# A change to a kernel

A Trainium2 kernel in raw Bass. Each change is traced through the code before it is run; then its result is given, and at the end why.

## The inputs

The reference program's inputs, by name, type and shape:

~~~text
L0_attn_x: float32 [2, 2048, 256]
L0_attn_Wq: float32 [256, 256]
L0_attn_bq: float32 [256]
L0_attn_Wk: float32 [256, 256]
L0_attn_bk: float32 [256]
L0_attn_Wv: float32 [256, 256]
L0_attn_bv: float32 [256]
L0_attn_Wo: float32 [256, 256]
L0_attn_bo: float32 [256]
L0_ffn_w_g: float32 [256, 8]
L0_ffn_c_fc: float32 [8, 256, 1024]
L0_ffn_c_proj: float32 [8, 1024, 256]
L0_c: float32 [2, 256]
L0_wmod: float32 [256, 1536]
~~~

## The kernel

This version passes the check below. Parts that the changes do not touch are left out, as marked.

~~~python
from contextlib import ExitStack
import numpy as np
import concourse.bass as bass
from concourse import mybir
B, T, D = 2, 2048, 256
N = B * T
H, DH = 16, 16
BH = B * H
NE, HID = 8, 1024
P = 128
TT = N // P
KC = D // P
CAP = int(2 * 1.25 * N / NE)
CAP += CAP % 2
SLOTS = NE * CAP
BLK = 256
NB = CAP // BLK
assert NB * BLK == CAP
PAIRS_AT = SLOTS + BLK
EMPTY_AT = PAIRS_AT + 2 * N
XROWS = EMPTY_AT + SLOTS
RW = D + 1
EPS = 1e-5
QT = 8
UQ = QT * P
NKT = T // P
VW = 32
KS = 6 * DH
PRO = 65
PU = 33
def adaln_block(nc, x, wqk, bqk, wv, bv, wo, bo, wg, cfc, cproj, c, wmod, trig, consts, out):
    f32, bf16, i32, f32r = mybir.dt.float32, mybir.dt.bfloat16, mybir.dt.int32, mybir.dt.float32r
    ALU, ACT, AX = mybir.AluOpType, mybir.ActivationFunctionType, mybir.AxisListType
    qs = nc.dram_tensor("q_parts", [BH, 3 * DH, T], bf16, kind="Internal").ap()
    ks = nc.dram_tensor("k_parts", [BH, 3 * DH, T], bf16, kind="Internal").ap()
    os_ = nc.dram_tensor("o_heads", [2, BH, DH + 1, T], f32, kind="Internal").ap()
    linv = nc.dram_tensor("inv_sums", [BH, T], f32, kind="Internal").ap()
    xe = nc.dram_tensor("rows", [XROWS, RW], f32, kind="Internal").ap()
    ctx = ExitStack()
    with ctx:
        def sb(name, shape, dt=f32, stack=ctx):
            return stack.enter_context(nc.sbuf_tensor(name, shape, dt))
        def sem(name):
            return ctx.enter_context(nc.semaphore(name))
        xs = sb("xs", [P, TT, D])
        cst = sb("cst", [P, 330])
# ... lines 47 to 51 left out
        bc = sb("bc", [P, 4, B, D])
        GA, GB, CB, SB = range(4)
        bob = sb("bob", [P, D])
        wo_s = sb("wo_s", [P, KC, D])
        wg_s = sb("wg_s", [P, KC, NE])
        bv_s = sb("bv_s", [P, KC])
        modc = sb("modc", [P, 4, KC, B])
# ... lines 59 to 66 left out
        vall = sb("vall", [P, BH, NKT, DH + 1], stack=att)
# ... lines 68 to 70 left out
        kex = sb("kex", [KS + 3, 2, T], bf16, att)
        vst = sb("vst", [P, 2, NKT, VW], stack=att)
        pr = sb("pr", [P, 4, UQ], stack=att)
        osb = sb("osb", [P, 2 * RW], stack=att)
        zero = osb[:]
# ... lines 76 to 78 left out
        nil = sb("nil", [P, QT], stack=att)
# ... lines 80 to 90 left out
        gts = pr[:, 0, 0:2 * D].rearrange("p (a d) -> p a d", a=2)
# ... lines 92 to 94 left out
        rep = parts[:, 0, 0, :, :].rearrange("p s n -> p (s n)").bitcast(f32) \
            .rearrange("p (k b n) -> p k b n", k=KC, b=B)[:, :, :, 0:P]
        wm = stk[:].rearrange("p a n -> p (a n)").bitcast(f32)[:, 0:KC * 6 * D].rearrange("p (k n) -> p k n", k=KC)
# ... lines 98 to 103 left out
        ls = sb("ls", [P, 256], stack=epi)
        cxT = sb("cxT", [P, KC, T], stack=epi)
        lT = sb("lT", [P, KC, T], stack=epi)
# ... lines 107 to 134 left out
        base = sb("base", [P, 2, NE], stack=rt)
        first0 = sb("first0", [P, NE], stack=rt)
        onesm = sb("onesm", [P, P], stack=rt)
        rt.close()
        ps = ctx.enter_context(nc.psum_tensor("ps", [P, 8, 512], f32))
        bank = [ps[:, b, :] for b in range(8)]
        names = """c_in w_in x_in0 x_in1 x_in2 x_in3 zero_set zero_out v_one
            sil_exp sil_rep modc_mm bc_mm mod_done dch pch ach std_in std_out xn_done xT_mm hT_done
            qk_mm qk_used v_mm v_used r_done hi_done mid_in mid_done lo_in lo_done parts_out0 parts_out1 idb
            mxld0 mxld1 exld0 exld1 item mxfree nm_done nmp_done shift0 shift1
            vst_done st_mm p_done pv_mm o_done oout0 oout1
            bo_mm bo_done wo_in l_in l_rec l_out lb_in cx_in cx_pool cx_dve wog_set xb_set h2_set wo_mm x1_done xn2_done
            h2T_mm h2T_act h2T_dve lg_mm lg_out
            ex_in ex_done oh_done cum_mm idx_done slots_in wt_in wt_hi wt_done xr_in0 xr_in1 tx_mm xT_hi xT_sb
            fc_mm hh_done ht_done hl_done pj_mm y_done y_out0 y_out1 g_in0 g_in1 g_in2 g_in3 g_in4 g_in5 g_in6 g_in7 er_set tgt_done idcol w0_done yw_done comb out_done""".split()
        S = {n: sem(n) for n in names}
        block = ctx.enter_context(nc.Block())
        def turned(i, u):
            if isinstance(i, int) and 4 * i + u == 0:
                return 33
            quiet = isinstance(i, int) and 4 * i + u == 2 * BH - 1
            return v1(i, 4 * PU, PRO + PU * (u - 1) + (1 if quiet else 11))
        def v1(i, a, c_):
            return i * a + c_
        NBODY = BH // 2
        SPLIT = NBODY // B
        TB = TT // B
        ZN, ZP = PAIRS_AT // P // 2, N // B // P // 2
        GOES = ((0, H), (H, 2 * H - 2), (2 * H - 2, 2 * H))
        def chunks(go):
            h0, h1 = GOES[go]
            return [(c % KC, max(h0, 8 * c), min(h1, 8 * c + 8)) for c in range(h0 // 8, (h1 + 7) // 8)]
        FETCHED = [sum(len(chunks(j)) for j in range(go + 1)) for go in range(3)]
        @block.sync
        def _(sp):
            sp.dma_start(cT[:], c).then_inc(S["c_in"], 16)
            sp.dma_start(wm, wmod.rearrange("(k p) n -> p k n", p=P)).then_inc(S["c_in"], 16)
            sp.dma_start(cst[:], consts).then_inc(S["c_in"], 16)
            sp.dma_start(wo_s[:], wo.rearrange("(k p) n -> p k n", p=P)).then_inc(S["wo_in"], 16)
            sp.dma_start(bv_s[:], bv).then_inc(S["wo_in"], 16)
            sp.dma_start(bob[:], bo.rearrange("(a n) -> a n", a=1).broadcast_to([P, D])).then_inc(S["wo_in"], 16)
            xv = x.rearrange("b (t p) d -> p (b t) d", p=P)
            def load_x(q):
                sp.dma_start(xs[:, 8 * q:8 * q + 8, :], xv[:, 8 * q:8 * q + 8, :]).then_inc(S[f"x_in{q}"], 16)
            load_x(0)
            sp.dma_start(wqk_s[:], wqk.rearrange("(k p) s n -> p k s n", p=P)).then_inc(S["w_in"], 16)
            sp.dma_start(bqk_s[:], bqk).then_inc(S["w_in"], 16)
            sp.dma_start(wv_s[:], wv.rearrange("(k p) n -> p k n", p=P)).then_inc(S["w_in"], 16)
            sp.dma_start(trg[:], trig).then_inc(S["w_in"], 16)
            sp.dma_start(wg_s[:], wg.rearrange("(k p) n -> p k n", p=P)).then_inc(S["w_in"], 16)
            for q in range(1, 4):
                load_x(q)
            def load_stacks(qd, kd, par, head, sm):
                for dst, scr, q in ((qd, qs, True), (kd, ks, False)):
                    sp.dma_start(dst[0:48, par, :], scr[head, :, :]).then_inc(sm, 16)
                    src = scr[head, 0:32, :] if q else scr[head, 16:48, :]
                    sp.dma_start(dst[48:80, par, :], src).then_inc(sm, 16)
                    src = scr[head, 0:16, :] if q else scr[head, 32:48, :]
                    sp.dma_start(dst[80:96, par, :], src).then_inc(sm, 16)
            def shift(par, half, count):
                sp.wait_ge(S["mxfree"], count)
                dst = qex[KS:KS + 3, par, UQ * half:UQ * half + UQ].rearrange("r (t q) -> r t q", t=QT)
                sp.dma_start(dst, nms[:, half, :]).then_inc(S[f"shift{half}"], 16)
            zv = xe[0:PAIRS_AT, :].rearrange("(p r) d -> p (r d)", p=P)
            zp = xe[PAIRS_AT + N:PAIRS_AT + N + N // B, :].rearrange("(p r) d -> p (r d)", p=P)
            for g in range(8):
# ... lines 201 to 209 left out
                if g == 0:
                    sp.wait_ge(S["zero_set"], 1)
                for z in range(ZN * g // 8, ZN * (g + 1) // 8):
                    sp.dma_start(zv[:, 2 * RW * z:2 * RW * z + 2 * RW], zero).then_inc(S["zero_out"], 16)
                for z in range(ZP * g // 8, ZP * (g + 1) // 8):
                    sp.dma_start(zp[:, 2 * RW * z:2 * RW * z + 2 * RW], zero).then_inc(S["zero_out"], 16)
                if g == 3:
                    for par in range(2):
# ... lines 218 to 224 left out
            def body(i, last):
                for n in range(2):
# ... lines 227 to 236 left out
                    for half in range(2):
                        sp.wait_ge(S["o_done"], v1(i, 4, 2 * n + half + 1))
                        for g in range(4):
                            q0 = UQ * half + 512 * (g % 2)
                            sp.dma_start(os_[g // 2, head, :, q0:q0 + 512],
                                         osb[32 * g:32 * g + DH + 1, 0:512]).then_inc(S[f"oout{half}"], 16)
                        if half == 0 and not final:
                            shift(1 - n, 0, turned(i, 2 * n + 2))
            with sp.Fori(0, NBODY - 1) as i:
                body(i, False)
            body(NBODY - 1, True)
            w1v = cfc.rearrange("e (k p) n -> e p k n", p=P)
            w2v = cproj.rearrange("e (k p) n -> e p k n", p=P)
            def load_weights(e):
                sp.dma_start(stg[:, 0, :].rearrange("p (k n) -> p k n", k=KC), w1v[e]).then_inc(S["wt_in"], 16)
                sp.dma_start(stg[:, 1, :].rearrange("p (k n) -> p k n", n=D), w2v[e]).then_inc(S["wt_in"], 16)
            sp.wait_ge(S["o_done"], 2 * BH)
            load_weights(0)
            sp.wait_ge(S["wt_done"], 2)
            load_weights(1)
            sp.wait_ge(S["slots_in"], 2 * TT * 16)
            def load_rows(par, blk):
                sp.dma_start(xr[:, par], xe.rearrange("(g t p) d -> g p t d", p=P, t=2)[blk]) \
                    .then_inc(S[f"xr_in{par}"], 16)
            load_rows(0, 0)
            load_rows(1, 1)
            def moe_body(i, last):
                for n in range(2 * NB):
                    if not (last and n >= 2 * NB - 2):
                        sp.wait_ge(S["tx_mm"], v1(i, 2 * NB, n + 1))
                        sp.wait_ge(S["tgt_done"], v1(i, 2 * NB, n + 1))
                        load_rows(n % 2, i * (2 * NB) + (n + 2))
                    if n == 2 and not last:
                        sp.wait_ge(S["wt_done"], v1(i, 4, 4))
                        load_weights(i * 2 + 2)
                    if n == NB + 2 and not last:
                        sp.wait_ge(S["wt_done"], v1(i, 4, 6))
                        load_weights(i * 2 + 3)
# ... lines 275 to 288 left out
            sp.wait_ge(S["out_done"], 16 * (TT // 4))
            sp.wait_ge(S["zero_out"], 16 * (ZN + ZP))
        @block.vector
        def _(dve):
            V = nc.vector
            chain = [0]
            def link(ins):
                chain[0] += 1
                ins.then_inc(S["dch"], 1)
                dve.wait_ge(S["dch"], chain[0])
            def stats_of(n0, n1):
                for t in range(n0, n1):
                    last = V.bn_stats(stats[:, t, :], xs[:, t, :])
                link(last)
                for t in range(n0, n1):
                    last = V.bn_aggr(mv[:, t, :], stats[:, t, :])
                link(last)
            def norm_std(k, n0, n1):
                V.tensor_scalar(std[:, n0:n1], mv[:, n0:n1, 1], EPS, None, ALU.add).then_inc(S["std_in"], 1)
                dve.wait_ge(S["std_out"], k)
                link(V.reciprocal(rstd[:, n0:n1], std[:, n0:n1]))
            dve.wait_ge(S["sil_exp"], 1)
            link(V.tensor_scalar(sl[:, 1], sl[:, 0], 1.0, None, ALU.add))
            link(V.reciprocal(sl[:, 2], sl[:, 1]))
            link(V.tensor_tensor(sl[:, 0], cT[:], sl[:, 2], ALU.mult))
            V.tensor_copy(rep, sl[:, 0].unsqueeze(3).broadcast_to([P, KC, B, P])).then_inc(S["sil_rep"], 1)
            V.memset(zero, 0.0).then_inc(S["zero_set"], 1)
            V.memset(nil[:], 0.0).then_inc(S["v_one"], 1)
            V.memset(vst[:], 0.0).then_inc(S["v_one"], 1)
            V.memset(vall[:, :, :, DH:DH + 1], 1.0).then_inc(S["v_one"], 1)
            V.memset(kex[KS:KS + 3, :, :], 1.0).then_inc(S["v_one"], 1)
            dve.wait_ge(S["c_in"], 48)
            V.tensor_copy(identb[:], ident).then_inc(S["idb"], 1)
            dve.wait_ge(S["x_in0"], 16)
            stats_of(0, 8)
            norm_std(1, 0, 8)
            dve.wait_ge(S["modc_mm"], 1)
            mc = bank[0][:, 0:16].rearrange("p (j k b) -> p j k b", j=4, k=KC)
            V.tensor_copy(modc[:, 0:4:2], mc[:, 0:4:2])
            link(V.tensor_scalar(modc[:, 1:4:2], mc[:, 1:4:2], 1.0, None, ALU.add))
            for j in (GA, GB):
                dve.wait_ge(S["bc_mm"], j + 1)
                for b in range(B):
                    g = bank[1 + j][:, D * b:D * b + D]
                    V.tensor_scalar(gts[:, 0], g, 0.0, 2.0, ALU.is_ge, ALU.mult)
                    link(V.tensor_scalar(gts[:, 1], g, -1.0, 0.25, ALU.mult, ALU.max))
                    link(V.tensor_tensor(gts[:, 1], g, gts[:, 1], ALU.max))
                    link(V.scalar_tensor_tensor(bc[:, j, b], gts[:, 0], -1.0, gts[:, 1], ALU.add, ALU.mult))
            dve.wait_ge(S["bc_mm"], CB + 1)
            V.tensor_scalar(bc[:, CB], bank[1 + CB].rearrange("p (b n) -> p b n", b=B), 1.0, None, ALU.add)
            dve.wait_ge(S["bc_mm"], SB + 1)
            V.tensor_copy(bc[:, SB], bank[1 + SB].rearrange("p (b n) -> p b n", b=B)).then_inc(S["mod_done"], 1)
            dve.wait_ge(S["wo_in"], 48)
            V.tensor_copy(rep[:, :, 0, :], bv_s[:].unsqueeze(2).broadcast_to([P, KC, P])).then_inc(S["bo_done"], 1)
            dve.wait_ge(S["bo_mm"], 1)
            V.tensor_tensor(bob[:], bank[5][:, 0:D], bob[:], ALU.add).then_inc(S["bo_done"], 1)
            def normed(g):
                if g >= 2:
                    dve.wait_ge(S["xT_mm"], 2 * (g - 1))
                for t in range(4):
                    n = 4 * g + t
                    V.tensor_scalar(xn[:, g % 2, t, :], xs[:, n, :], mv[:, n, 0:1], rstd[:, n:n + 1],
                                    ALU.subtract, ALU.mult).then_inc(S["xn_done"], 1)
            normed(0)
            dve.wait_ge(S["w_in"], 80)
            for g in range(8):
                if g in (1, 3, 5):
                    q = (g + 1) // 2
                    dve.wait_ge(S[f"x_in{q}"], 16)
                    stats_of(8 * q, 8 * q + 8)
                    norm_std(1 + q, 8 * q, 8 * q + 8)
# ... lines 360 to 378 left out
            def reduce_item(i, c_, q, kq, par, first_of_unit, units_before):
                dve.wait_ge(S["item"], v1(i, 4 * PU, c_ + 1))
                if first_of_unit and (units_before is not None):
                    dve.wait_ge(S["nm_done"], units_before)
                V.reduce_max(mxp[:, par, q, kq:kq + 1], bank[4 + c_ % 3], AX.X).then_inc(S["mxfree"], 1)
            def unit_max(i, c_, par, count):
                dve.wait_ge(S["mxfree"], v1(i, 4 * PU, c_ + 1))
                V.tensor_reduce(nm[:, par, :], mxp[:, par], AX.X, ALU.max, negate=True).then_inc(S["nm_done"], 1)
            for k in range(32):
                reduce_item(0, k, k // 4, k % 4, 0, False, None)
# ... lines 389 to 393 left out
            def att_body(i, last):
                for u in range(4):
                    base = PRO + PU * u
                    quiet = last and u >= 2
                    for k in range(32):
# ... lines 399 to 402 left out
                        if k == 10 and not (last and u == 3):
# ... lines 404 to 408 left out
                            dve.wait_ge(S[f"shift{par}"], v1(i, 32, 16 * heads)) \
                                if (heads or not isinstance(i, int)) else None
                            V.tensor_copy(nms[:, par, :], src).then_inc(S["mxfree"], 1)
                        if not quiet:
                            c_ = base + k + (k >= 10)
# ... lines 414 to 420 left out
            def inv_sums(go):
                rows = slice(0, 8 * (GOES[go][1] - GOES[go][0]))
                dve.wait_ge(S["l_in"], 32 * (go + 1))
                V.reciprocal(ls[rows, :], ls[rows, :]).then_inc(S["l_rec"], 1)
# ... lines 425 to 465 left out
            def over_e(a):
                shape = list(a.shape) + [NE]
                return a.unsqueeze(len(a.shape)).broadcast_to(shape)
            def over_t(a):
                return a.unsqueeze(1).broadcast_to([P, TB, NE])
            def pick(b, k, src):
                link(V.tensor_reduce(m12[:, 0, b], src, AX.X, ALU.max))
                link(V.tensor_tensor(lw2[:, b], src, over_e(m12[:, 0, b]), ALU.is_equal))
                link(V.tensor_tensor(lw2[:, b], lw2[:, b], over_t(iota_m8), ALU.mult))
                link(V.tensor_reduce(rk[:, 0, k, :], lw2[:, b], AX.X, ALU.min))
                return V.tensor_tensor(oh[:, b, k], over_t(iota_m8), over_e(rk[:, 0, k, :]), ALU.is_equal)
            def flat(a):
                return a.rearrange("p t e -> p (t e)")
# ... lines 479 to 521 left out
            V.tensor_tensor(cxT[rows, c_, :], cxT[rows, c_, :], lT[rows, c_, :], ALU.mult).then_inc(S["cx_dve"], 1)
# ... lines 523 to 549 left out
            def low_weights(i, e):
                for j, w in enumerate((w1p, w2p)):
                    hi, lo = (w[c_][:, e % 2].rearrange("p k n -> p (k n)") for c_ in range(2))
                    dve.wait_ge(S["wt_hi"], v1(i, 4, 2 * e + j + 1))
                    V.tensor_tensor(lo, stg[:, j, :], hi.bitcast(f32), ALU.subtract).then_inc(S["wt_done"], 1)
# ... lines 555 to 557 left out
            def low_parts(i, n):
                for hf in range(2):
                    dve.wait_ge(S["ht_done"], v1(i, 4 * NB, 2 * n + hf + 1))
                    V.tensor_tensor(hdp[1][:, n % 2, 4 * hf:4 * hf + 4, :], hd[:, hf],
                                    hdp[0][:, n % 2, 4 * hf:4 * hf + 4, :].bitcast(f32), ALU.subtract) \
                        .then_inc(S["hl_done"], 1)
            def targets(i, n):
                first = isinstance(i, int) and i * 2 * NB + n < 2
                dve.wait_ge(S[f"xr_in{n % 2}"], v1(i, 16 * NB, 16 * (n // 2 + 1)))
                if not first:
                    dve.wait_ge(S[f"y_out{n % 2}"], v1(i, 32 * NB, 32 * (n // 2)))
                row = xr[:, n % 2, :, D]
                V.scalar_tensor_tensor(er[:, 0], row, 0.0, slot_row, ALU.is_equal, ALU.mult).then_inc(S["er_set"], 1)
                dve.wait_ge(S["er_set"], v1(i, 4 * NB, 2 * n + 1))
                V.tensor_scalar(slot_row, slot_row, float(BLK), None, ALU.add)
                V.tensor_tensor(er[:, 1], er[:, 0], row, ALU.add).then_inc(S["er_set"], 1)
                dve.wait_ge(S["er_set"], v1(i, 4 * NB, 2 * n + 2))
                V.tensor_copy(tgt[:, n % 2], er[:, 1]).then_inc(S["tgt_done"], 1)
            def xt_out(i, n):
                targets(i, n)
                dve.wait_ge(S["tx_mm"], v1(i, 2 * NB, n + 1))
                if not (isinstance(i, int) and i * 2 * NB + n < 2):
                    dve.wait_ge(S["fc_mm"], v1(i, 4 * NB, 2 * (n - 1)))
                src = bank[6 + n % 2].rearrange("p (k s) -> p k s", k=KC)
                V.tensor_copy(xTp[0][:, n % 2], src).then_inc(S["xT_hi"], 1)
                dve.wait_ge(S["xT_hi"], v1(i, 2 * NB, n + 1))
                V.tensor_tensor(xTp[1][:, n % 2], src, xTp[0][:, n % 2].bitcast(f32), ALU.subtract) \
                    .then_inc(S["xT_sb"], 1)
            def y_out(i, n):
                for t in range(2):
                    dve.wait_ge(S["pj_mm"], v1(i, 4 * NB, 2 * n + t + 1))
                    V.tensor_copy(yb[:, n % 2, t, 0:D], bank[4 + t][:, 0:D]).then_inc(S["y_done"], 1)
            xt_out(0, 0)
            def moe_body(i, last):
                for n in range(2 * NB):
                    low_parts(i, n)
                    if not (last and n == 2 * NB - 1):
                        xt_out(i, n + 1)
                    y_out(i, n)
                    if n == 1 and not (isinstance(i, int) and i == 0):
                        low_weights(i, 1)
                    if n == NB + 1 and not last:
                        low_weights(i, 2)
# ... lines 601 to 610 left out
                link(m)
                gb = bc[:, GB, q // (TB // 4)].unsqueeze(1).broadcast_to([P, 4, D])
                V.tensor_tensor(yp[:, q, 0], yp[:, q, 1], gb, ALU.mult).then_inc(S["yw_done"], 1)
        @block.scalar
        def _(act):
            A = nc.scalar
            act.wait_ge(S["c_in"], 48)
            A.activation(sl[:, 0], cT[:], ACT.Exp, scale=-1.0).then_inc(S["sil_exp"], 1)
            def root(q):
                part = slice(8 * q, 8 * q + 8)
                act.wait_ge(S["std_in"], q + 1)
                A.activation(std[:, part], std[:, part], ACT.Sqrt).then_inc(S["std_out"], 1)
            root(0)
            def scale_h(g):
                for k in range(KC):
                    act.wait_ge(S["xT_mm"], 2 * g + k + 1)
                    if g >= 2:
                        act.wait_ge(S["v_mm"], g - 1)
                    if g == 0:
                        act.wait_ge(S["mod_done"], 1)
                    b = g // 4
                    A.activation(hT[:, g % 2, k, :], bank[k], ACT.Identity, scale=modc[:, 1, k, b:b + 1],
                                 bias=modc[:, 0, k, b:b + 1]).then_inc(S["hT_done"], 1)
            def values(m):
                act.wait_ge(S["v_mm"], m + 1)
                b, k0 = m // 4, m % 4 * 4
                if m == 0:
                    act.wait_ge(S["v_one"], 4)
                for j in range(2):
                    src = bank[6 + j].rearrange("p (t h d) -> p t h d", t=2, h=H)
                    for t in range(2):
                        A.activation(vall[:, b * H:(b + 1) * H, k0 + 2 * j + t, 0:DH], src[:, t],
                                     ACT.Copy).then_inc(S["v_used"], 1)
            def high(m):
                act.wait_ge(S["r_done"], 2 * (m + 1))
                if m >= 2:
                    act.wait_ge(S[f"parts_out{m % 2}"], 12 * 16 * (m // 2))
                if m == 0:
                    act.wait_ge(S["bo_mm"], 1)
                A.activation(parts[:, m % 2, 0], rq[:, m % 2], ACT.Copy).then_inc(S["hi_done"], 1)
            def middle(m):
                act.wait_ge(S["mid_in"], m + 1)
                A.activation(parts[:, m % 2, 1], rq[:, m % 2], ACT.Copy).then_inc(S["mid_done"], 1)
            def low(m):
                act.wait_ge(S["lo_in"], m + 1)
                A.activation(parts[:, m % 2, 2], rq[:, m % 2], ACT.Copy).then_inc(S["lo_done"], 1)
# ... lines 657 to 672 left out
            def exp_step(i, c_):
                act.wait_ge(S["st_mm"], v1(i, 64, c_ + 1))
                if not (isinstance(i, int) and i == 0 and c_ < 4):
                    act.wait_ge(S["pv_mm"], v1(i, 32, c_ // 2 - 1))
                s = c_ % 2
                A.activation(pr[:, c_ % 4, :], ps[:, 2 * s:2 * s + 2, :].rearrange("p a n -> p (a n)"), ACT.Exp,
                             scale=0.25).then_inc(S["p_done"], 1)
            def att_body(i, last, split=False):
                for u in range(4):
                    for k in range(NKT):
                        if not ((last or split) and u == 3 and k >= NKT - 2):
                            exp_step(i, NKT * u + k + 2)
                    act.wait_ge(S["pv_mm"], v1(i, 32, NKT // 2 * (u + 1)))
                    if isinstance(i, int) and i == 0 and u == 0:
                        act.wait_ge(S["zero_out"], 16 * (ZN + ZP))
                    else:
                        act.wait_ge(S[f"oout{(u + 1) % 2}"], v1(i, 128, 64 * ((u + 1) // 2)))
                    A.activation(osb[:, 0:512], bank[7], ACT.Copy).then_inc(S["o_done"], 1)
            def batch_end(b):
                n0 = TB * b
                act.wait_ge(S["std_in"], 5 + b)
                A.activation(std[:, n0:n0 + TB], std[:, n0:n0 + TB], ACT.Sqrt).then_inc(S["std_out"], 1)
                for t in range(n0, n0 + TB, 2):
                    act.wait_ge(S["h2T_mm"], t + 1)
                    if t >= 2:
                        act.wait_ge(S["lg_mm"], t - 1)
                    for k in range(KC):
                        m = A.activation(h2T[:, 0, k, :], bank[4][:, P * k:P * k + P], ACT.Identity,
                                         scale=modc[:, 3, k, b:b + 1], bias=modc[:, 2, k, b:b + 1])
                    m.then_inc(S["h2T_act"], 1)
# ... lines 703 to 715 left out
            def high_parts(i, e):
                act.wait_ge(S["wt_in"], v1(i, 64, 32 * (e + 1)))
                for j, w in enumerate((w1p, w2p)):
                    A.activation(w[0][:, e % 2].rearrange("p k n -> p (k n)"), stg[:, j, :], ACT.Copy) \
                        .then_inc(S["wt_hi"], 1)
# ... lines 721 to 724 left out
            def gelu(i, n):
                for hf in range(2):
                    act.wait_ge(S["fc_mm"], v1(i, 4 * NB, 2 * n + hf + 1))
                    if hf == 0 and not (isinstance(i, int) and i * 2 * NB + n < 2):
                        act.wait_ge(S["pj_mm"], v1(i, 4 * NB, 2 * (n - 1)))
                    src = ps[:, 2 * hf:2 * hf + 2, :].rearrange("p a n -> p (a n)")
                    A.activation(hdp[0][:, n % 2, 4 * hf:4 * hf + 4, :].rearrange("p m s -> p (m s)"), src,
                                 ACT.Gelu).then_inc(S["hh_done"], 1)
                    if not (isinstance(i, int) and i * 2 * NB + n < 1):
                        act.wait_ge(S["hl_done"], v1(i, 4 * NB, 2 * (n - 1) + hf + 1))
                    act.wait_ge(S["hh_done"], v1(i, 4 * NB, 2 * n + hf + 1))
                    A.activation(hd[:, hf].rearrange("p m s -> p (m s)"), src, ACT.Gelu).then_inc(S["ht_done"], 1)
            def moe_body(i, last):
                for n in range(2 * NB):
                    gelu(i, n)
                    if n == 0 and not (isinstance(i, int) and i == 0):
                        high_parts(i, 1)
                    if n == NB and not last:
                        high_parts(i, 2)
# ... lines 744 to 749 left out
                    act.wait_ge(S[f"g_in{t // 4}"], 32)
                y = yp[:, t // 4, 0, t % 4, :]
                A.activation(y, y, ACT.Copy, scale=pw[:, 0, t:t + 1]).then_inc(S["w0_done"], 1)
        @block.gpsimd
        def _(pool):
            G = nc.gpsimd
            for g in range(8):
                pool.wait_ge(S["hi_done"], g + 1)
                G.tensor_tensor(rq[:, g % 2], rq[:, g % 2], parts[:, g % 2, 0], ALU.subtract).then_inc(S["mid_in"], 1)
                pool.wait_ge(S["mid_done"], g + 1)
                G.tensor_tensor(rq[:, g % 2], rq[:, g % 2], parts[:, g % 2, 1], ALU.subtract).then_inc(S["lo_in"], 1)
            def split_max(i, count, par):
                if not (isinstance(i, int) and i == 0 and count <= 2):
                    pool.wait_ge(S["mxfree"], turned(i, count - 3))
                pool.wait_ge(S["nm_done"], v1(i, 4, count))
                chn = lambda ins, k: (ins.then_inc(S["pch"], 1), pool.wait_ge(S["pch"], v1(i, 16, 4 * (count - 1) + k)))
                chn(G.tensor_tensor(nmp[:, par, 0], nm[:, par], nil[:], ALU.add), 1)
                chn(G.tensor_tensor(nmr[:, par, 0], nm[:, par], nmp[:, par, 0], ALU.subtract), 2)
                chn(G.tensor_tensor(nmp[:, par, 1], nmr[:, par, 0], nil[:], ALU.add), 3)
                chn(G.tensor_tensor(nmr[:, par, 1], nmr[:, par, 0], nmp[:, par, 1], ALU.subtract), 4)
                G.tensor_tensor(nmp[:, par, 2], nmr[:, par, 1], nil[:], ALU.add).then_inc(S["nmp_done"], 1)
            def stage_values(i, n, head):
                G.tensor_copy(vst[:, n, :, 0:DH + 1], vall[:, head]).then_inc(S["vst_done"], 1)
            pool.wait_ge(S["v_used"], 32)
            pool.wait_ge(S["v_one"], 4)
            stage_values(0, 0, 0)
            split_max(0, 1, 0)
# ... lines 777 to 800 left out
                            else:
                                normalise(1, n - 1 + half)
            def load_sums(go):
                h0, h1 = GOES[go]
                for half in range(2):
                    pool.wait_ge(S[f"oout{half}"], h1 * 4 * 16)
                for half in range(2):
                    if half:
                        pool.wait_ge(S["l_in"], 32 * go + 16)
                    pool.dma_start(ls[0:8 * (h1 - h0), :], os_[half, h0:h1, DH, :],
                                   accum_op=ALU.add if half else ALU.bypass).then_inc(S["l_in"], 16)
            def scale_by_ga(b):
                pool.wait_ge(S["bo_done"], 2)
                if b:
                    pool.wait_ge(S["wo_mm"], TB)
                for k in range(KC):
                    G.tensor_tensor(wog[:, k, :], wo_s[:, k, :], bc[:, GA, b], ALU.mult).then_inc(S["wog_set"], 1)
                G.tensor_tensor(gbo[:], bob[:], bc[:, GA, b], ALU.mult).then_inc(S["wog_set"], 1)
                pool.wait_ge(S["wog_set"], 3 * b + 3)
                tiles = xs[:, TB * b:TB * b + TB, :]
                G.tensor_tensor(tiles, tiles, gbo[:].unsqueeze(1).broadcast_to([P, TB, D]), ALU.add) \
                    .then_inc(S["xb_set"], 1)
            def load_outputs(go):
                h0, h1 = GOES[go]
                pool.wait_ge(S["l_rec"], go + 1)
                pool.dma_start(linv[h0:h1, :], ls[0:8 * (h1 - h0), :]).then_inc(S["l_out"], 16)
                pool.wait_ge(S["l_out"], 16 * (go + 1))
                for k, a, b in chunks(go):
                    rows = slice(DH * (a % 8), DH * (a % 8) + DH * (b - a))
                    pool.dma_start(cxT[rows, k, :], os_[0, a:b, 0:DH, :]).then_inc(S["cx_in"], 16)
                pool.wait_ge(S["cx_in"], 16 * FETCHED[go])
                for k, a, b in chunks(go):
                    rows = slice(DH * (a % 8), DH * (a % 8) + DH * (b - a))
                    pool.dma_start(cxT[rows, k, :], os_[1, a:b, 0:DH, :], accum_op=ALU.add).then_inc(S["lb_in"], 16)
                    pool.dma_start(lT[rows, k, :], linv[a:b, :].unsqueeze(1).broadcast_to([b - a, DH, T])) \
                        .then_inc(S["lb_in"], 16)
            def normalise(go, j):
                k, a, b = chunks(go)[j]
                rows = slice(0, DH * (b - a))
                pool.wait_ge(S["lb_in"], 32 * FETCHED[go])
                for q in range(4):
                    part = slice(512 * q, 512 * q + 512)
                    G.tensor_tensor(cxT[rows, k, part], cxT[rows, k, part], lT[rows, k, part], ALU.mult) \
                        .then_inc(S["cx_pool"], 1)
            def h_rows(b):
                for q in range(4):
                    n0 = TB * b + 4 * q
                    pool.wait_ge(S["h2T_mm"], n0 + 4)
                    tiles = h2[:, n0:n0 + 4, 0:D]
                    G.tensor_tensor(tiles, tiles, bc[:, CB, b].unsqueeze(1).broadcast_to([P, 4, D]), ALU.mult) \
                        .then_inc(S["ach"], 1)
                    pool.wait_ge(S["ach"], 4 * b + q + 1)
                    G.tensor_tensor(tiles, tiles, bc[:, SB, b].unsqueeze(1).broadcast_to([P, 4, D]), ALU.add) \
                        .then_inc(S["h2_set"], 1)
            def scatter(b):
                n0 = TB * b
                pool.wait_ge(S["idx_done"], b + 1)
                pool.wait_ge(S["h2_set"], 4 * b + 4)
                pool.wait_ge(S["zero_out"], 16 * (ZN + ZP))
                for k in range(2):
                    if b or k:
# ... lines 862 to 890 left out
                pool.wait_ge(S["yw_done"], q + 1)
                tiles = xs[:, 4 * q:4 * q + 4, :]
                G.tensor_tensor(tiles, tiles, yp[:, q, 0], ALU.add).then_inc(S["comb"], 1)
        @block.tensor
        def _(pe):
            M = nc.tensor.matmul
            pe.wait_ge(S["c_in"], 48)
            pe.wait_ge(S["sil_rep"], 1)
            for j, src in enumerate((0, 1, 3, 4)):
                for f in range(KC):
                    o = bank[0][:, (j * KC + f) * B:(j * KC + f) * B + B]
                    for k in range(KC):
                        m = M(o, wm[:, k, src * D + f * P:src * D + f * P + P], sl[:, 0, k, :],
                              start=(k == 0), stop=(k == KC - 1))
            m.then_inc(S["modc_mm"], 1)
            for j, src in ((GA, 2), (GB, 5), (CB, 4), (SB, 3)):
                for b in range(B):
                    for k in range(KC):
                        m = M(bank[1 + j][:, D * b:D * b + D], rep[:, k, b, :], wm[:, k, src * D:src * D + D],
                              start=(k == 0), stop=(k == KC - 1))
                m.then_inc(S["bc_mm"], 1)
            pe.wait_ge(S["bo_done"], 1)
            for k in range(KC):
                m = M(bank[5][:, 0:D], rep[:, k, 0, :], wo_s[:, k, :], start=(k == 0), stop=(k == KC - 1))
            m.then_inc(S["bo_mm"], 1)
            pe.wait_ge(S["mod_done"], 1)
            pe.wait_ge(S["w_in"], 80)
            for g in range(8):
                pe.wait_ge(S["xn_done"], 4 * g + 4)
                if g == 0:
                    pe.wait_ge(S["bo_done"], 2)
                for k in range(KC):
                    if g >= 1:
                        pe.wait_ge(S["hT_done"], 2 * (g - 1) + k + 1)
                    for t in range(4):
                        m = nc.tensor.transpose(bank[k][:, P * t:P * t + P], xn[:, g % 2, t, P * k:P * k + P], ident)
                    m.then_inc(S["xT_mm"], 1)
                pe.wait_ge(S["hT_done"], 2 * g + 2)
                for s in range(2):
                    if g >= 1:
                        pe.wait_ge(S["qk_used"], 2 * (g - 1) + s + 1)
                    for ab in range(2):
                        for k in range(KC):
                            m = M(bank[2 + 2 * s + ab], wqk_s[:, k, 2 * s + ab, :], hT[:, g % 2, k, :],
                                  start=(k == 0), stop=(k == KC - 1))
# ... lines 936 to 943 left out
            def score(i, par, item, q, kq, free):
                if free:
                    pe.wait_ge(S["mxfree"], v1(i, 4 * PU, item - 2))
                M(bank[4 + item % 3], qmx[:, par, P * q:P * q + P], kmx[:, par, 512 * kq:512 * kq + 512],
                  start=True, stop=True).then_inc(S["item"], 1)
            def turn(i, item, par, count):
                pe.wait_ge(S["nmp_done"], v1(i, 4, count))
                pe.wait_ge(S["mxfree"], v1(i, 4 * PU, item - 2))
                nc.tensor.transpose(bank[4 + item % 3].bitcast(bf16)[0:3 * QT, 0:P],
                                    nmp[:, par].rearrange("p c t -> p (c t)"), identb[:]).then_inc(S["item"], 1)
            def scoresT(i, c_):
                n, half, k = c_ // 32 % 2, c_ // NKT % 2, c_ % NKT
                if not (isinstance(i, int) and i == 0 and c_ < 2):
                    pe.wait_ge(S["p_done"], v1(i, 64, c_ - 1))
                s = c_ % 2
                for j in range(2):
                    q0 = UQ * half + 512 * j
                    m = M(bank[2 * s + j], kex[:, n, P * k:P * k + P], qex[:, n, q0:q0 + 512], start=True, stop=True)
                m.then_inc(S["st_mm"], 1)
            def unit_ready(i, c_):
                n, half = c_ // 32 % 2, c_ // NKT % 2
                if half == 0:
                    pe.wait_ge(S[f"exld{n}"], v1(i, 96, 96 * (c_ // 64 + 1)))
                pe.wait_ge(S[f"shift{half}"], v1(i, 32, 16 * (c_ // 32 + 1)))
            def weigh(i, c_):
                n, unit, k = c_ // 32 % 2, c_ // NKT, c_ % NKT
                pe.wait_ge(S["p_done"], v1(i, 64, c_ + 2))
                if k == 0 and not (isinstance(i, int) and i == 0 and unit == 0):
                    pe.wait_ge(S["o_done"], v1(i, 4, unit))
                if k == 0 and unit % 2 == 0:
                    pe.wait_ge(S["vst_done"], v1(i, 2, n + 1))
                for g in range(4):
                    odd, q0 = g // 2, 512 * (g % 2)
                    m = M(bank[7][32 * g:32 * g + VW, :], vst[:, n, k + odd, :], pr[:, (c_ + odd) % 4, q0:q0 + 512],
                          start=(k == 0), stop=(k == NKT - 2), tile_position=(0, 32 * g))
                m.then_inc(S["pv_mm"], 1)
# ... lines 980 to 992 left out
            def count_pairs(b):
                pe.wait_ge(S["oh_done"], b + 1)
                ohf = oh[:, b].rearrange("p k t e -> p (k t e)")
                M(bank[5][:, 0:256], tri, ohf, start=True, stop=True)
                M(bank[5][:, 256:512], onesm[:], ohf, start=True, stop=True).then_inc(S["cum_mm"], 1)
# ... lines 998 to 1004 left out
                        def maxima(m):
                            if not quiet:
                                score(i, 1 - n, base + m + (m >= 10), QT * half + m // 4, m % 4, True)
# ... lines 1008 to 1025 left out
            def logits(t):
                pe.wait_ge(S["h2T_dve" if t % 2 else "h2T_act"], t // 2 + 1)
                for k in range(KC):
                    m = M(bank[6][:, NE * (t % TB):NE * (t % TB) + NE], h2T[:, t % 2, k, :], wg_s[:, k, :],
                          start=(k == 0), stop=(k == KC - 1))
                m.then_inc(S["lg_mm"], 1)
# ... lines 1032 to 1070 left out
            def turn_rows(i, n):
                pe.wait_ge(S[f"xr_in{n % 2}"], v1(i, 16 * NB, 16 * (n // 2 + 1)))
                if not (isinstance(i, int) and i * 2 * NB + n < 2):
                    pe.wait_ge(S["xT_sb"], v1(i, 2 * NB, n - 1))
                for k in range(KC):
                    for t in range(2):
                        m = nc.tensor.transpose(bank[6 + n % 2][:, BLK * k + P * t:BLK * k + P * t + P],
                                                xr[:, n % 2, t, P * k:P * k + P], ident)
                m.then_inc(S["tx_mm"], 1)
            pe.wait_ge(S["idx_done"], B)
            turn_rows(0, 0)
            PAIRS = ((0, 0), (0, 1), (1, 0))
# ... lines 1083 to 1119 left out
_ORDER = ["x", "wqk", "bqk", "wv", "bv", "wo", "bo", "wg", "cfc", "cproj", "c", "wmod", "trig", "consts"]
def kernel(L0_attn_x, L0_attn_Wq, L0_attn_bq, L0_attn_Wk, L0_attn_bk, L0_attn_Wv, L0_attn_bv, L0_attn_Wo,
# ... lines 1122 to 1129 left out
    ang = np.tile((np.arange(T, dtype=np.float32)[:, None] * inv[None]).T, (H, 1))
    consts = np.zeros((P, 330), np.float32)
# ... lines 1132 to 1147 left out
    args = [nc.dram_tensor(k, arrays[k].shape, mybir.dt.from_np(arrays[k].dtype), kind="ExternalInput").ap()
            for k in _ORDER]
    out = nc.dram_tensor("out", (B, T, D), mybir.dt.float32, kind="ExternalOutput").ap()
# ... lines 1151 to 1154 left out
~~~

## The check

Each version is built for the chip and then run in the instruction-level simulator with its race detector on. The run must end, and the outputs must be finite and agree with the reference within bounds. A version can fail by a data race, a semaphore race, a deadlock, NaN or inf, wrong values, a read of memory that it has not written, or a refusal by the build. The simulator fills memory that was never written with NaN and refuses most reads of bytes that still belong to an earlier tile.

## Change 1, to the kernel above

~~~diff
--- before.py
+++ after.py
@@ -138,8 +138,8 @@
         rt.close()
         ps = ctx.enter_context(nc.psum_tensor("ps", [P, 8, 512], f32))
         bank = [ps[:, b, :] for b in range(8)]
-        names = """c_in w_in x_in0 x_in1 x_in2 x_in3 zero_set zero_out v_one
-            sil_exp sil_rep modc_mm bc_mm mod_done dch pch ach std_in std_out xn_done xT_mm hT_done
+        names = """c_in wmod_in w_in x_in0 x_in1 x_in2 x_in3 zero_set zero_out v_one
+            sil_exp sil_rep modc_mm modc_set bc_mm mod_done dch pch ach std_in std_out xn_done xT_mm hT_done
             qk_mm qk_used v_mm v_used r_done hi_done mid_in mid_done lo_in lo_done parts_out0 parts_out1 idb
             mxld0 mxld1 exld0 exld1 item mxfree nm_done nmp_done shift0 shift1
             vst_done st_mm p_done pv_mm o_done oout0 oout1
@@ -168,8 +168,8 @@
         @block.sync
         def _(sp):
             sp.dma_start(cT[:], c).then_inc(S["c_in"], 16)
-            sp.dma_start(wm, wmod.rearrange("(k p) n -> p k n", p=P)).then_inc(S["c_in"], 16)
-            sp.dma_start(cst[:], consts).then_inc(S["c_in"], 16)
+            sp.dma_start(wm, wmod.rearrange("(k p) n -> p k n", p=P)).then_inc(S["wmod_in"], 16)
+            sp.dma_start(cst[:], consts).then_inc(S["wmod_in"], 16)
             sp.dma_start(wo_s[:], wo.rearrange("(k p) n -> p k n", p=P)).then_inc(S["wo_in"], 16)
             sp.dma_start(bv_s[:], bv).then_inc(S["wo_in"], 16)
             sp.dma_start(bob[:], bo.rearrange("(a n) -> a n", a=1).broadcast_to([P, D])).then_inc(S["wo_in"], 16)
@@ -250,7 +250,7 @@
             def load_weights(e):
                 sp.dma_start(stg[:, 0, :].rearrange("p (k n) -> p k n", k=KC), w1v[e]).then_inc(S["wt_in"], 16)
                 sp.dma_start(stg[:, 1, :].rearrange("p (k n) -> p k n", n=D), w2v[e]).then_inc(S["wt_in"], 16)
-            sp.wait_ge(S["o_done"], 2 * BH)
+            sp.wait_ge(S["cx_dve"], 1)
             load_weights(0)
             sp.wait_ge(S["wt_done"], 2)
             load_weights(1)
@@ -312,12 +312,7 @@
             link(V.reciprocal(sl[:, 2], sl[:, 1]))
             link(V.tensor_tensor(sl[:, 0], cT[:], sl[:, 2], ALU.mult))
             V.tensor_copy(rep, sl[:, 0].unsqueeze(3).broadcast_to([P, KC, B, P])).then_inc(S["sil_rep"], 1)
-            V.memset(zero, 0.0).then_inc(S["zero_set"], 1)
-            V.memset(nil[:], 0.0).then_inc(S["v_one"], 1)
-            V.memset(vst[:], 0.0).then_inc(S["v_one"], 1)
-            V.memset(vall[:, :, :, DH:DH + 1], 1.0).then_inc(S["v_one"], 1)
-            V.memset(kex[KS:KS + 3, :, :], 1.0).then_inc(S["v_one"], 1)
-            dve.wait_ge(S["c_in"], 48)
+            dve.wait_ge(S["wmod_in"], 32)
             V.tensor_copy(identb[:], ident).then_inc(S["idb"], 1)
             dve.wait_ge(S["x_in0"], 16)
             stats_of(0, 8)
@@ -325,23 +320,7 @@
             dve.wait_ge(S["modc_mm"], 1)
             mc = bank[0][:, 0:16].rearrange("p (j k b) -> p j k b", j=4, k=KC)
             V.tensor_copy(modc[:, 0:4:2], mc[:, 0:4:2])
-            link(V.tensor_scalar(modc[:, 1:4:2], mc[:, 1:4:2], 1.0, None, ALU.add))
-            for j in (GA, GB):
-                dve.wait_ge(S["bc_mm"], j + 1)
-                for b in range(B):
-                    g = bank[1 + j][:, D * b:D * b + D]
-                    V.tensor_scalar(gts[:, 0], g, 0.0, 2.0, ALU.is_ge, ALU.mult)
-                    link(V.tensor_scalar(gts[:, 1], g, -1.0, 0.25, ALU.mult, ALU.max))
-                    link(V.tensor_tensor(gts[:, 1], g, gts[:, 1], ALU.max))
-                    link(V.scalar_tensor_tensor(bc[:, j, b], gts[:, 0], -1.0, gts[:, 1], ALU.add, ALU.mult))
-            dve.wait_ge(S["bc_mm"], CB + 1)
-            V.tensor_scalar(bc[:, CB], bank[1 + CB].rearrange("p (b n) -> p b n", b=B), 1.0, None, ALU.add)
-            dve.wait_ge(S["bc_mm"], SB + 1)
-            V.tensor_copy(bc[:, SB], bank[1 + SB].rearrange("p (b n) -> p b n", b=B)).then_inc(S["mod_done"], 1)
-            dve.wait_ge(S["wo_in"], 48)
-            V.tensor_copy(rep[:, :, 0, :], bv_s[:].unsqueeze(2).broadcast_to([P, KC, P])).then_inc(S["bo_done"], 1)
-            dve.wait_ge(S["bo_mm"], 1)
-            V.tensor_tensor(bob[:], bank[5][:, 0:D], bob[:], ALU.add).then_inc(S["bo_done"], 1)
+            V.tensor_scalar(modc[:, 1:4:2], mc[:, 1:4:2], 1.0, None, ALU.add).then_inc(S["modc_set"], 1)
             def normed(g):
                 if g >= 2:
                     dve.wait_ge(S["xT_mm"], 2 * (g - 1))
@@ -350,6 +329,22 @@
                     V.tensor_scalar(xn[:, g % 2, t, :], xs[:, n, :], mv[:, n, 0:1], rstd[:, n:n + 1],
                                     ALU.subtract, ALU.mult).then_inc(S["xn_done"], 1)
             normed(0)
+            for j in (GA, GB):
+                dve.wait_ge(S["bc_mm"], j + 1)
+                for b in range(B):
+                    g = bank[4 + j][:, D * b:D * b + D]
+                    V.tensor_scalar(gts[:, 0], g, 0.0, 2.0, ALU.is_ge, ALU.mult)
+                    link(V.tensor_scalar(gts[:, 1], g, -1.0, 0.25, ALU.mult, ALU.max))
+                    link(V.tensor_tensor(gts[:, 1], g, gts[:, 1], ALU.max))
+                    link(V.scalar_tensor_tensor(bc[:, j, b], gts[:, 0], -1.0, gts[:, 1], ALU.add, ALU.mult))
+            dve.wait_ge(S["bc_mm"], CB + 1)
+            V.tensor_scalar(bc[:, CB], bank[4 + CB].rearrange("p (b n) -> p b n", b=B), 1.0, None, ALU.add)
+            dve.wait_ge(S["bc_mm"], SB + 1)
+            V.tensor_copy(bc[:, SB], bank[4 + SB].rearrange("p (b n) -> p b n", b=B)).then_inc(S["mod_done"], 1)
+            dve.wait_ge(S["wo_in"], 48)
+            V.tensor_copy(rep[:, :, 0, :], bv_s[:].unsqueeze(2).broadcast_to([P, KC, P])).then_inc(S["bo_done"], 1)
+            dve.wait_ge(S["bo_mm"], 1)
+            V.tensor_tensor(bob[:], bank[3][:, 0:D], bob[:], ALU.add).then_inc(S["bo_done"], 1)
             dve.wait_ge(S["w_in"], 80)
             for g in range(8):
                 if g in (1, 3, 5):
@@ -614,7 +609,7 @@
         @block.scalar
         def _(act):
             A = nc.scalar
-            act.wait_ge(S["c_in"], 48)
+            act.wait_ge(S["c_in"], 16)
             A.activation(sl[:, 0], cT[:], ACT.Exp, scale=-1.0).then_inc(S["sil_exp"], 1)
             def root(q):
                 part = slice(8 * q, 8 * q + 8)
@@ -627,7 +622,7 @@
                     if g >= 2:
                         act.wait_ge(S["v_mm"], g - 1)
                     if g == 0:
-                        act.wait_ge(S["mod_done"], 1)
+                        act.wait_ge(S["modc_set"], 1)
                     b = g // 4
                     A.activation(hT[:, g % 2, k, :], bank[k], ACT.Identity, scale=modc[:, 1, k, b:b + 1],
                                  bias=modc[:, 0, k, b:b + 1]).then_inc(S["hT_done"], 1)
@@ -753,6 +748,13 @@
         @block.gpsimd
         def _(pool):
             G = nc.gpsimd
+            G.memset(zero, 0.0).then_inc(S["zero_set"], 1)
+            G.memset(nil[:], 0.0).then_inc(S["v_one"], 1)
+            G.memset(vst[:], 0.0).then_inc(S["v_one"], 1)
+            G.memset(vall[:, :, :, DH:DH + 1], 1.0).then_inc(S["v_one"], 1)
+            pool.wait_ge(S["v_one"], 3)
+            G.memset(kex[KS:KS + 3, :, :], 1.0).then_inc(S["v_one"], 1)
+            pool.wait_ge(S["v_one"], 4)
             for g in range(8):
                 pool.wait_ge(S["hi_done"], g + 1)
                 G.tensor_tensor(rq[:, g % 2], rq[:, g % 2], parts[:, g % 2, 0], ALU.subtract).then_inc(S["mid_in"], 1)
@@ -804,11 +806,24 @@
                 h0, h1 = GOES[go]
                 for half in range(2):
                     pool.wait_ge(S[f"oout{half}"], h1 * 4 * 16)
-                for half in range(2):
-                    if half:
-                        pool.wait_ge(S["l_in"], 32 * go + 16)
-                    pool.dma_start(ls[0:8 * (h1 - h0), :], os_[half, h0:h1, DH, :],
-                                   accum_op=ALU.add if half else ALU.bypass).then_inc(S["l_in"], 16)
+                sums = ls[0:8 * (h1 - h0), :]
+                pool.dma_start(sums, os_[0, h0:h1, DH, :]).then_inc(S["l_in"], 16)
+                if go == 2:
+                    outputs_in(go)
+                pool.wait_ge(S["l_in"], 32 * go + 16)
+                pool.dma_start(sums, os_[1, h0:h1, DH, :], accum_op=ALU.add).then_inc(S["l_in"], 16)
+                if go == 2:
+                    outputs_add(go)
+            def rows_of(a, b):
+                return slice(DH * (a % 8), DH * (a % 8) + DH * (b - a))
+            def outputs_in(go):
+                for k, a, b in chunks(go):
+                    pool.dma_start(cxT[rows_of(a, b), k, :], os_[0, a:b, 0:DH, :]).then_inc(S["cx_in"], 16)
+            def outputs_add(go):
+                pool.wait_ge(S["cx_in"], 16 * FETCHED[go])
+                for k, a, b in chunks(go):
+                    pool.dma_start(cxT[rows_of(a, b), k, :], os_[1, a:b, 0:DH, :], accum_op=ALU.add) \
+                        .then_inc(S["lb_in"], 16)
             def scale_by_ga(b):
                 pool.wait_ge(S["bo_done"], 2)
                 if b:
@@ -825,14 +840,11 @@
                 pool.wait_ge(S["l_rec"], go + 1)
                 pool.dma_start(linv[h0:h1, :], ls[0:8 * (h1 - h0), :]).then_inc(S["l_out"], 16)
                 pool.wait_ge(S["l_out"], 16 * (go + 1))
+                if go < 2:
+                    outputs_in(go)
+                    outputs_add(go)
                 for k, a, b in chunks(go):
-                    rows = slice(DH * (a % 8), DH * (a % 8) + DH * (b - a))
-                    pool.dma_start(cxT[rows, k, :], os_[0, a:b, 0:DH, :]).then_inc(S["cx_in"], 16)
-                pool.wait_ge(S["cx_in"], 16 * FETCHED[go])
-                for k, a, b in chunks(go):
-                    rows = slice(DH * (a % 8), DH * (a % 8) + DH * (b - a))
-                    pool.dma_start(cxT[rows, k, :], os_[1, a:b, 0:DH, :], accum_op=ALU.add).then_inc(S["lb_in"], 16)
-                    pool.dma_start(lT[rows, k, :], linv[a:b, :].unsqueeze(1).broadcast_to([b - a, DH, T])) \
+                    pool.dma_start(lT[rows_of(a, b), k, :], linv[a:b, :].unsqueeze(1).broadcast_to([b - a, DH, T])) \
                         .then_inc(S["lb_in"], 16)
             def normalise(go, j):
                 k, a, b = chunks(go)[j]
@@ -894,7 +906,7 @@
         @block.tensor
         def _(pe):
             M = nc.tensor.matmul
-            pe.wait_ge(S["c_in"], 48)
+            pe.wait_ge(S["wmod_in"], 32)
             pe.wait_ge(S["sil_rep"], 1)
             for j, src in enumerate((0, 1, 3, 4)):
                 for f in range(KC):
@@ -906,19 +918,17 @@
             for j, src in ((GA, 2), (GB, 5), (CB, 4), (SB, 3)):
                 for b in range(B):
                     for k in range(KC):
-                        m = M(bank[1 + j][:, D * b:D * b + D], rep[:, k, b, :], wm[:, k, src * D:src * D + D],
+                        m = M(bank[4 + j][:, D * b:D * b + D], rep[:, k, b, :], wm[:, k, src * D:src * D + D],
                               start=(k == 0), stop=(k == KC - 1))
                 m.then_inc(S["bc_mm"], 1)
             pe.wait_ge(S["bo_done"], 1)
             for k in range(KC):
-                m = M(bank[5][:, 0:D], rep[:, k, 0, :], wo_s[:, k, :], start=(k == 0), stop=(k == KC - 1))
+                m = M(bank[3][:, 0:D], rep[:, k, 0, :], wo_s[:, k, :], start=(k == 0), stop=(k == KC - 1))
             m.then_inc(S["bo_mm"], 1)
-            pe.wait_ge(S["mod_done"], 1)
+            pe.wait_ge(S["modc_set"], 1)
             pe.wait_ge(S["w_in"], 80)
             for g in range(8):
                 pe.wait_ge(S["xn_done"], 4 * g + 4)
-                if g == 0:
-                    pe.wait_ge(S["bo_done"], 2)
                 for k in range(KC):
                     if g >= 1:
                         pe.wait_ge(S["hT_done"], 2 * (g - 1) + k + 1)
@@ -926,6 +936,8 @@
                         m = nc.tensor.transpose(bank[k][:, P * t:P * t + P], xn[:, g % 2, t, P * k:P * k + P], ident)
                     m.then_inc(S["xT_mm"], 1)
                 pe.wait_ge(S["hT_done"], 2 * g + 2)
+                if g == 0:
+                    pe.wait_ge(S["bo_done"], 2)
                 for s in range(2):
                     if g >= 1:
                         pe.wait_ge(S["qk_used"], 2 * (g - 1) + s + 1)
~~~

### Trace

1. The hunks in order:
   - Semaphore names `wmod_in` and `modc_set` are added.
   - SP: `wm` and `cst` loads count on `wmod_in`; `cT` alone stays on `c_in`.
   - SP: `load_weights(0)` waits on `cx_dve` 1, not `o_done` 64.
   - DVE: five memsets go (osb, nil, vst, vall, kex), and the `identb` copy waits on `wmod_in` 32.
   - DVE: the `modc` scalar op signals `modc_set`; the gate, CB, SB and `bob` block moves behind `normed(0)`, reading banks 4–7 and 3.
   - ACT: `c_in` 16; `scale_h` waits on `modc_set`.
   - Pool: the memsets arrive at its head.
   - Pool: `load_sums(2)` fetches `cxT` early; helpers `rows_of`, `outputs_in`, `outputs_add`; `load_outputs` reduced.
   - PE: `wmod_in` 32, banks 4+j and 3, `modc_set`; the `bo_done` 2 wait moves below the first transposes.

2. Input semaphores. `c_in` now receives one increment of 16, and ACT's `act.wait_ge(S["c_in"], 16)` matches it. ACT's first instruction reads only `cT`. `wmod_in` receives two loads of 16, and both its printed waits ask for 32. Could a partial count pass? No: 32 is the full total. The Trainium skill, on DMA, says that only the full increment means all data landed. DVE reads `cT` only after `sil_exp`, which follows ACT's wait. PE reads `wm` and `ident` after 32.

3. Start-up on PE, by hand. The `modc` matmuls write bank 0 and raise `modc_mm`. Then `bc_mm` rises 1..4 as GA→bank 4, GB→5, CB→6, SB→7. PE waits on `bo_done` 1, writes bank 3 and raises `bo_mm`. It waits on `modc_set`, `w_in` 80 and `xn_done` 4, transposes into banks 0 and 1, waits on `hT_done` 2, then `bo_done` 2, then writes Q/K into banks 2–5.

   Can DVE read a bank while PE writes it? DVE reads bank 4 after `bc_mm` 1 while PE may be in 5, 6 or 7; each next read waits for its own count. Bank 3 is read after `bo_mm` 1. Bank 0 is rewritten by the transposes only after `modc_set`, which trails both DVE reads of bank 0 on the in-order queue. Bank 1 no longer holds a gate.

   The first rewrite of banks 3, 4 and 5 is by the Q/K matmuls, behind `bo_done` 2; DVE gives that after all reads of banks 4–7 and on the read of bank 3 itself. The value matmuls in banks 6 and 7 come later still. The PSUM rule by bank is kept.

4. Is there a cycle? DVE needs `sil_exp` (ACT), `wmod_in`, `x_in0`, `std_out` 1 (ACT's `root(0)` directly after exp) and `modc_mm`. It then gives `modc_set`, runs `normed(0)` (g=0 has no `xT_mm` wait) and gives `xn_done` 4. It waits on `bc_mm` 1..4, for which PE needs nothing further. It gives `mod_done` and `bo_done` 1. PE answers with `bo_mm`; DVE gives `bo_done` 2. ACT's `scale_h(0)` needs `xT_mm` and `modc_set`, both given. `mod_done` has no printed waiter left, which is harmless. The start runs through.

5. `modc` data. The `link` is replaced by an increment on the second writer. Does `modc_set` also cover `V.tensor_copy(modc[:, 0:4:2], ...)`? The two ops write disjoint columns. The Trainium skill on VectorE has a strict FIFO queue and a pipe that drains between ops, so the later op's completion follows the earlier's. ACT waits on `modc_set` before reading column 0 or 1. `batch_end` reads columns 2 and 3 later on the same engine.

6. `rep` and `gts`. `rep` lies in `parts`. PE reads it for all `bc` groups; DVE overwrites `rep[:, :, 0, :]` after `bc_mm` 4; PE reads it after `bo_done` 1; ACT's `high(0)` waits on `bo_mm` 1. `gts` lies in `pr`, written by ACT's `exp_step` only in attention. Its DVE chain keeps each link, and `chain[0]` counts at build time, so one link fewer shifts all targets together.

7. `normed(0)` now writes `xn` while PE may still read `wm` and `rep`; formerly it came after `bo_mm`. Could `xn` share bytes with `stk`, `parts` or `gts`? The declaration of `xn` is in left-out lines. No printed alias ties it to them: `rep` names `parts`, `wm` names `stk`, `gts` names `pr`. This stays a small unproven point.

8. Pool memsets. Increments on `v_one` are nil 1, vst 2, vall 3, kex 4; the wait for 3 precedes the fourth increment's instruction, so only the first three can meet it. ACT's `values(0)` waits for 4, before writing `vall` columns 0..15; the memset takes column 16. Pool reads `nil`, `vst` and `vall` after waiting for 4, which also settles the hazard between its cores. SP waits on `zero_set` before reading osb; ACT writes osb after `zero_out`. All targets are SBUF, which GpSimd may write.

   Does `kex` rows 96..98 reach PE ordered? Pool's 4-wait precedes `split_max`, then `nmp_done`, PE's `turn`, DVE's `nms` copy, `mxfree`, SP's `shift`, `shift0`, and PE's `unit_ready`. It does. The memsets may now run ahead of DVE's read of `cT`, but no printed line places `cT` inside those buffers.

9. Epilogue chunk arithmetic. `GOES` gives chunks: go 0 → (0,0,8),(1,8,16); go 1 → (0,16,24),(1,24,30); go 2 → (1,30,32). FETCHED is 2, 4, 5. `rows_of(30,32)` is 96..128.

   In `load_sums(2)`, both `oout` waits ask for 32·64 = 2048, all head stores. The half-0 sums raise `l_in` to 80, and `outputs_in(2)` raises `cx_in` to 80. The wait for 32·2+16 = 80 matches, then the accumulate follows. `outputs_add(2)` waits for `cx_in` 16·5 = 80. Each accumulating DMA thus waits for the earlier write, as the Trainium skill on DMA asks. `lb_in` totals 32·5 = 160, as before.

10. Can go 2's early `lb_in` increment satisfy go 1's wait for 128? `normalise(1, n-1+half)` sits inside `att_body`. `load_sums(2)` needs the last head's stores, so its natural place is after that body; its call is left out. On the same Pool program order go 1's waits come first.

    Could go 2 overwrite batch 0's `cxT` rows 96..128 of k=1 while PE still reads them? Go 1 already overwrites other rows of the same contraction operand, read by the same matmuls, and is earlier on Pool. Whatever order protects go 1 protects go 2; those lines are left out.

11. `lT` is still loaded after `l_out`, and `ls` is refilled by the next `load_sums` only after `l_out`. `outputs_in` and `outputs_add` are defined after `load_sums` in the text, but are looked up when called.

12. `cx_dve` 1. The printed increment multiplies `cxT[rows, c_, :]` by `lT`, which needs go 2's rows since Pool's `normalise` takes rows from 0 only. That implies all `oout`, hence all `o_done`, so it is a later gate than before for `stg`. Does DVE need weights before it? `low_weights` is defined further down, and SP has no store left to issue before the gate. `wt_in` counts are unchanged. No cycle appears.

13. Forecast: no fault follows from the printed lines. The riskiest new access is PE's transposes and Q/K matmuls among banks still holding modulation results; `pe.wait_ge(S["modc_set"], 1)` and the moved `pe.wait_ge(S["bo_done"], 2)` close it. What remains is hidden aliasing of `xn` and hidden call order on Pool, either of which could show as a data race. A pass is expected.

Verdict before the run: it passes the check (chance of passing: 77 in 100).

### Result

The version passed the check.

## Why change 1 passed

A near version failed with a data race:

~~~text
RaceCondition: Serialization hazard (Pool instruction with Q7 core 6 writing SBUF partitions 96-111 then Pool instruction with Q7 core 0 writing SBUF partitions 96-111): the earlier instruction is Pool instruction #8 and engine Pool is only synchronized with Pool instructions through #4 when the current instruction issues; two Q7 cores both reading, or both writing, the same 16 SBUF partitions at the same time can corrupt data and hang the Pool engine (seen on trn2 hardware). Make the Pool engine wait for the earlier instruction's completion before it issues the current one.
Earlier instruction:
[cut]
~~~

From that version to this one:

~~~diff
--- before.py
+++ after.py
@@ -753,5 +753,7 @@
             G.memset(vst[:], 0.0).then_inc(S["v_one"], 1)
             G.memset(vall[:, :, :, DH:DH + 1], 1.0).then_inc(S["v_one"], 1)
+            pool.wait_ge(S["v_one"], 3)
             G.memset(kex[KS:KS + 3, :, :], 1.0).then_inc(S["v_one"], 1)
+            pool.wait_ge(S["v_one"], 4)
             for g in range(8):
                 pool.wait_ge(S["hi_done"], g + 1)
~~~

The fragile place is the `kex` memset now issued on Pool. `KS` is 6·16 = 96, so `kex[KS:KS + 3, :, :]` starts at partition 96, and Q7 core 0 writes it. The memsets before it cover the tile from partition 0, where core 6 writes partitions 96-111. The buffers differ, but the two cores serve the same 16 partitions.

The Trainium skill's GPSIMD page says that consecutive Pool instructions are no barrier between cores. The deciding rule, that two cores both writing the same 16 partitions is a hazard, comes from the message.

`pool.wait_ge(S["v_one"], 3)` holds the `kex` memset until nil, vst and vall are complete. The near version lacked that line, and its message reports core 6, then core 0, writing 96-111, with Pool synchronized only through #4 when #8 was the earlier instruction. It names no source lines; the likely pair is the `vall` memset and the `kex` memset.

`pool.wait_ge(S["v_one"], 4)` guards the other direction: the following subtraction on `rq` must not start core 6 while core 0 still writes. The near version lacks this line too, but its run stopped at one pair, so the second wait alone is not run. In the kernel before the change these memsets were on VectorE, with no Q7 cores.

On a chip. No chip run of this version is shown, and a pass in the simulator leaves that open.

The trace in hindsight. The forecast was right, but step 8 only brushed the deciding place. It treated the wait for 3 as a matter of semaphore counting and, though it named `kex` rows 96..98, never noted that core 0 there meets core 6's partitions. Its "settles the hazard between its cores" credits the wait for 4 alone.

One statement in step 8 is false: "Pool reads `nil`, `vst` and `vall`". `stage_values` writes `vst` and reads `vall`.

The counts in steps 2, 3, 9 and 10 recount correctly. Steps 7, 10 and 12 leaned on left-out lines: the bytes of `xn`, the call order on Pool, and `rows` at `cx_dve`. In the simulator the pass settles those doubts.

To carry over. When memsets move to GpSimd, compare each operand's start partition with that of the Pool instructions beside it: where the starts differ, two Q7 cores may serve the same 16 partitions even in different buffers, and if both read or both write them, a completion wait or an explicit drain must stand between them, before and after.
